# A change to a kernel

A Trainium2 kernel in Tile for eight cores. Each change is traced through the code before it is run; then its result is given, and at the end why.

## The inputs

From the reference program:

~~~python
kernel_name = 'mk_sandwich_d1_jaxref_r4_866f90'
~~~

The reference program's inputs, by name, type and shape, before any split over the cores:

~~~text
L0_attn_hidden_states: bfloat16 [8, 512, 512]
L0_attn_q_w: bfloat16 [512, 512]
L0_attn_q_b: bfloat16 [512]
L0_attn_k_w: bfloat16 [32, 512]
L0_attn_k_b: bfloat16 [32]
L0_attn_v_w: bfloat16 [32, 512]
L0_attn_v_b: bfloat16 [32]
L0_attn_o_w: bfloat16 [512, 512]
L0_attn_o_b: bfloat16 [512]
L0_ffn_router_weight: bfloat16 [8, 512]
L0_ffn_gate_up_proj: bfloat16 [8, 704, 512]
L0_ffn_down_proj: bfloat16 [8, 512, 352]
L0_ffn_sh_gate_w: bfloat16 [1408, 512]
L0_ffn_sh_up_w: bfloat16 [1408, 512]
L0_ffn_sh_down_w: bfloat16 [512, 1408]
L0_ffn_shared_gate_w: bfloat16 [1, 512]
~~~

## The kernel

This version passes the check below.

~~~python
import concourse.bass as bass
import concourse.tile as tile
from concourse import mybir
from concourse.libnrt import (
    PhysicalAddress,
    get_dma_mask_from_physical,
    logical_to_physical_core_id,
)
from concourse.masks import make_identity
FP = mybir.dt.float32
BF = mybir.dt.bfloat16
HF = mybir.dt.float16
I32 = mybir.dt.int32
U32 = mybir.dt.uint32
AF = mybir.ActivationFunctionType
OP = mybir.AluOpType
AX = mybir.AxisListType
ET = mybir.EngineType
GROUPS = [list(range(8))]
EPS = 1e-5
E_G1 = 256 + 704 + 704
E_G2 = 4 * 704
E_G3 = 3 * 512
E_G4 = 11 * 64
WARM = 12
NT = 15
def input_shard_spec():
    cores = ("core_a", "core_b", "hbm")
    return {
        "L0_attn_hidden_states": (cores, None, None),
        "L0_attn_o_w": (None, ("core_a", "core_b")),
        "L0_ffn_gate_up_proj": (cores, None, None),
        "L0_ffn_down_proj": (cores, None, None),
        "L0_ffn_sh_gate_w": (cores, None),
        "L0_ffn_sh_up_w": (cores, None),
        "L0_ffn_sh_down_w": (cores, None),
    }
SC = 64.0 / 9.0
def rstd_scaled(nc, pool, ve, n):
    y0 = pool.tile([128, n], I32, name="rs_y")
    nc.vector.tensor_scalar(y0[:], ve.bitcast(I32), -0.5, 1597463007.0, op0=OP.mult, op1=OP.add)
    y = y0[:].bitcast(FP)
    a = pool.tile([128, n], FP, name="rs_a")
    nc.vector.tensor_tensor(a[:], ve, y, op=OP.mult)
    t = pool.tile([128, n], FP, name="rs_t")
    nc.vector.tensor_tensor(t[:], a[:], y, op=OP.mult)
    w = pool.tile([128, n], FP, name="rs_w")
    nc.vector.scalar_tensor_tensor(w[:], t[:], -10.0 / 3.0, t[:], op0=OP.add, op1=OP.mult)
    r = pool.tile([128, n], FP, name="rs_r")
    nc.vector.scalar_tensor_tensor(r[:], w[:], 5.0, y, op0=OP.add, op1=OP.mult)
    return r[:]
def rstd(nc, pool, var, n):
    ve = pool.tile([128, n], FP, name="rs_v")
    nc.vector.tensor_scalar(ve[:], var, EPS, SC, op0=OP.add, op1=OP.mult)
    return rstd_scaled(nc, pool, ve[:], n)
def neg_mul(nc, pool, mean, rs, n):
    nb = pool.tile([128, n], FP, name="rs_b")
    nc.vector.scalar_tensor_tensor(nb[:], mean, -1.0, rs, op0=OP.mult, op1=OP.mult)
    return nb[:]
def sums_rstd(nc, pool, sm_, sq_, n):
    q = pool.tile([128, n], FP, name="mo_q")
    nc.vector.scalar_tensor_tensor(q[:], sm_, -SC / 512.0 / 512.0, sm_, op0=OP.mult, op1=OP.mult)
    mean = pool.tile([128, n], FP, name="mo_m")
    nc.vector.tensor_scalar(mean[:], sm_, 1.0 / 512.0, None, op0=OP.mult)
    v0 = pool.tile([128, n], FP, name="mo_v")
    nc.vector.scalar_tensor_tensor(v0[:], sq_, SC / 512.0, q[:], op0=OP.mult, op1=OP.add)
    ve = pool.tile([128, n], FP, name="mo_e")
    nc.vector.tensor_scalar(ve[:], v0[:], 0.0, EPS * SC, op0=OP.max, op1=OP.add)
    return mean[:], rstd_scaled(nc, pool, ve[:], n)
def kernel(tc: tile.TileContext, ins: dict, outs: list) -> None:
    nc = tc.nc
    out = outs[0]
    x_d = ins["L0_attn_hidden_states"]
    pid = nc.sync.partition_id()
    is0 = pid == 0
    half = pid % 2
    from contextlib import ExitStack
    with ExitStack() as es:
        P = lambda **k: es.enter_context(tc.tile_pool(**k))
        cst = P(name="cst", bufs=1)
        sm = P(name="sm", bufs=4)
        row0 = cst.tile([128, 128], BF, name="row0")
        nc.vector.memset(row0[:], 0.0)
        nc.vector.memset(row0[0:1, :], 1.0)
        ob = cst.tile([128, 512], BF, name="ob")
        nc.vector.memset(ob[:], 0.0)
        ident = cst.tile([128, 128], BF, name="ident")
        make_identity(nc, ident[:])
        x_sb = cst.tile([128, 4, 512], BF, name="x_sb")
        for t in range(2):
            nc.sync.dma_start(x_sb[:, 2 * t : 2 * t + 2, :], x_d[0, 256 * t : 256 * t + 256, :].rearrange("(t p) d -> p t d", p=128))
        rcv = P(name="rcv", bufs=1)
        g1 = rcv.tile([128, 8, E_G1], BF, name="g1")
        g2 = rcv.tile([128, 8, E_G2], BF, name="g2")
        g3 = rcv.tile([128, 8, E_G3], BF, name="g3")
        g4 = rcv.tile([128, 8, E_G4], BF, name="g4")
        act = P(name="act", bufs=1)
        as_ = ExitStack()
        A = lambda **k: as_.enter_context(tc.tile_pool(**k))
        raw = A(name="raw", bufs=1)
        qw = raw.tile([128, 4, 512], BF, name="qw")
        nc.sync.dma_start(qw[:], ins["L0_attn_q_w"].rearrange("(o p) d -> p o d", p=128))
        kvw = raw.tile([32, 2, 512], BF, name="kvw")
        nc.sync.dma_start(kvw[:, 0, :], ins["L0_attn_k_w"][:, :])
        nc.sync.dma_start(kvw[:, 1, :], ins["L0_attn_v_w"][:, :])
        kb4 = cst.tile([128, 1], BF, name="kb4")
        for j in range(4):
            nc.gpsimd.dma_start(kb4[32 * j : 32 * j + 32, :], ins["L0_attn_k_b"].rearrange("(p o) -> p o", o=1))
        qb = cst.tile([128, 4], BF, name="qb")
        with nc.allow_non_contiguous_dma(reason="bias"):
            nc.gpsimd.dma_start(qb[:], ins["L0_attn_q_b"].rearrange("(c p) -> p c", p=128))
        vb = cst.tile([128, 32], BF, name="vb")
        nc.gpsimd.dma_start(vb[:], ins["L0_attn_v_b"].rearrange("(o d) -> o d", o=1).broadcast_to([128, 32]))
        ow = raw.tile([128, 4, 128], BF, name="ow")
        for i, h in enumerate((half, 1 - half)):
            nc.sync.dma_start(ow[:, 2 * i : 2 * i + 2, :], ins["L0_attn_o_w"][bass.ds(h * 256, 256), :].rearrange("(b p) i -> p b i", p=128))
        sg1 = raw.tile([128, 2, 512], BF, name="sg1")
        sg2 = raw.tile([48, 2, 512], BF, name="sg2")
        for i, n in enumerate(["L0_ffn_sh_gate_w", "L0_ffn_sh_up_w"]):
            nc.sync.dma_start(sg1[:, i, :], ins[n][0:128, :])
            nc.sync.dma_start(sg2[:, i, :], ins[n][128:176, :])
        ge1 = raw.tile([128, 5, 512], BF, name="ge1")
        ge2 = raw.tile([64, 512], BF, name="ge2")
        nc.sync.dma_start(ge1[:], ins["L0_ffn_gate_up_proj"][0, 0:640, :].rearrange("(b p) d -> p b d", p=128))
        nc.sync.dma_start(ge2[:], ins["L0_ffn_gate_up_proj"][0, 640:704, :])
        de = raw.tile([128, 4, 352], BF, name="de")
        nc.sync.dma_start(de[:], ins["L0_ffn_down_proj"][0].rearrange("(b p) i -> p b i", p=128))
        sd = raw.tile([64, 1408], BF, name="sd")
        nc.sync.dma_start(sd[:], ins["L0_ffn_sh_down_w"][:, :])
        nc.sync.dma_start(ob[0:1, :], ins["L0_attn_o_b"].rearrange("(o d) -> o d", o=1))
        rw = raw.tile([16, 512], BF, name="rw")
        nc.sync.dma_start(rw[0:8, :], ins["L0_ffn_router_weight"][:, :])
        nc.sync.dma_start(rw[8:9, :], ins["L0_ffn_shared_gate_w"][:, :])
        identh = cst.tile([128, 128], HF, name="identh")
        nc.vector.tensor_copy(identh[:], ident[:])
        tri = cst.tile([128, 128], BF, name="tri")
        nc.gpsimd.memset(tri[:], 1.0)
        nc.gpsimd.affine_select(out=tri[:], in_=tri[:], compare_op=OP.is_ge, fill=0.0, base=0,
                                pattern=[[1, 128]], channel_multiplier=-1)
        triS = cst.tile([128, 128], BF, name="triS")
        nc.gpsimd.memset(triS[:], 1.0)
        nc.gpsimd.affine_select(out=triS[:], in_=triS[:], compare_op=OP.is_ge, fill=0.0, base=-1,
                                pattern=[[1, 128]], channel_multiplier=-1)
        ones128 = cst.tile([128, 128], BF, name="ones128")
        nc.vector.memset(ones128[:], 1.0)
        mbase = cst.tile([8, 40], BF, name="mbase")
        nc.gpsimd.memset(mbase[:, 0:32], 128.0)
        nc.gpsimd.memset(mbase[:, 32:40], 1.0)
        nc.gpsimd.affine_select(out=mbase[:, 0:32], in_=mbase[:, 0:32], compare_op=OP.is_ge, fill=0.0, base=-1,
                                pattern=[[0, 4], [1, 8]], channel_multiplier=-1)
        nc.gpsimd.affine_select(out=mbase[:, 32:40], in_=mbase[:, 32:40], compare_op=OP.is_ge, fill=0.0, base=0,
                                pattern=[[1, 8]], channel_multiplier=-1)
        thr = cst.tile([8, 4], FP, name="thr")
        nc.gpsimd.iota(thr[:], pattern=[[128, 4]], base=0, channel_multiplier=0, allow_small_or_imprecise_dtypes=True)
        jio = cst.tile([1, 16], FP, name="jio")
        nc.gpsimd.iota(jio[:], pattern=[[1, 16]], base=0, channel_multiplier=0, allow_small_or_imprecise_dtypes=True)
        zero = cst.tile([128, 512], HF, name="zero")
        nc.gpsimd.memset(zero[:], 0.0)
        dr = P(name="dr", bufs=1, space=bass.MemoryType.DRAM)
        xs_d = dr.tile([NT * 128, 512], HF, name="xs_d")
        ys_d = dr.tile([NT * 128, 512], BF, name="ys_d")
        ohs = cst.tile([128, 40], BF, name="ohs")
        nc.vector.memset(ohs[:], 0.0)
        iota8 = cst.tile([128, 8], FP, name="iota8")
        nc.gpsimd.iota(iota8[:], pattern=[[1, 8]], base=0, channel_multiplier=0,
                       allow_small_or_imprecise_dtypes=True)
        snd = A(name="snd", bufs=1)
        s1 = snd.tile([128, E_G1], BF, name="s1")
        s2 = snd.tile([128, E_G2], BF, name="s2")
        s3 = snd.tile([128, E_G3], BF, name="s3")
        s4 = snd.tile([128, E_G4], BF, name="s4")
        x2 = act.tile([128, 4, 512], FP, name="x2")
        hT = act.tile([128, 4, 512], HF, name="hT")
        ev = [0]
        def evac(o, i):
            ev[0] += 1
            if ev[0] % 3 == 5:
                nc.scalar.copy(o, i)
            else:
                nc.vector.tensor_copy(o, i)
        with as_:
            pmm = A(name="pmm", bufs=3, space=bass.MemoryType.PSUM)
            wk = A(name="wk", bufs=1)
            pp = A(name="pp", bufs=2)
            p3 = A(name="p3", bufs=3)
            at_ps = ExitStack()
            pav = at_ps.enter_context(tc.tile_pool(name="pav", bufs=1, space=bass.MemoryType.PSUM))
            psc = at_ps.enter_context(tc.tile_pool(name="psc", bufs=2, space=bass.MemoryType.PSUM))
            def mmf():
                return pmm.tile([128, 512], FP, name="mm")
            def mmb(dt=BF):
                return pmm.tile([128, 1024], dt, name="mm")
            warm = mmf()
            for i in range(WARM):
                nc.tensor.matmul(warm[:], row0[:], row0[:].unsqueeze(1).broadcast_to([128, 4, 128]), start=(i == 0), stop=(i == WARM - 1))
            wkv = wk.tile([128, 4, 160], BF, name="wkv")
            ps = mmb()
            for k in range(4):
                for i in range(2):
                    nc.tensor.transpose(ps[:, k * 64 + i * 32 : k * 64 + i * 32 + 32], kvw[:, i, k * 128 : k * 128 + 128], ident[0:32, 0:32])
            psv = ps[:, 0:256].rearrange("p (k c) -> p k c", c=64)
            nc.scalar.copy(wkv[:, :, 0:128].rearrange("p k (j c) -> p k j c", c=32),
                           psv[:, :, 0:32].unsqueeze(2).broadcast_to([128, 4, 4, 32]))
            nc.scalar.copy(wkv[:, :, 128:160], psv[:, :, 32:64])
            wq = wk.tile([128, 4, 512], BF, name="wq")
            for kk in range(2):
                ps = mmb()
                for k2 in range(2):
                    k = 2 * kk + k2
                    for o in range(4):
                        nc.tensor.transpose(ps[:, k2 * 512 + o * 128 : k2 * 512 + o * 128 + 128],
                                            qw[:, o, k * 128 : k * 128 + 128], ident[:])
                nc.scalar.copy(wq[:, 2 * kk : 2 * kk + 2, :].rearrange("p a b -> p (a b)"), ps[:])
            xn = act.tile([128, 4, 512], HF, name="xn")
            xT = wk.tile([128, 4, 512], HF, name="xT")
            st = sm.tile([128, 4, 6], FP, name="st")
            mv = sm.tile([128, 4, 2], FP, name="mv")
            for t in range(4):
                nc.vector.bn_stats(out=st[:, t, :], in_=x_sb[:, t, :])
            for t in range(4):
                nc.vector.bn_aggr(out=mv[:, t, :], in_=st[:, t, :])
            rs = rstd(nc, sm, mv[:, :, 1], 4)
            mx = wk.tile([128, 4], FP, name="mx")
            nc.gpsimd.tensor_copy(mx[:], mv[:, :, 0])
            mx2 = wk.tile([128, 4], FP, name="mx2")
            nc.gpsimd.tensor_tensor(mx2[:], mx[:], mx[:], op=OP.mult)
            nc.gpsimd.tensor_scalar(mx2[:], mx2[:], SC, None, op0=OP.mult)
            for t in range(4):
                nc.vector.tensor_scalar(xn[:, t, :], x_sb[:, t, :], mv[:, t, 0:1], rs[:, t : t + 1], op0=OP.subtract, op1=OP.mult)
                ps = mmb(HF)
                for k in range(4):
                    nc.tensor.transpose(ps[:, k * 128 : k * 128 + 128], xn[:, t, k * 128 : k * 128 + 128], identh[:])
                nc.scalar.copy(xT[:, :, t * 128 : t * 128 + 128], ps[:, 0:512].rearrange("p (a b) -> p a b", b=128))
            def shard_a(k):
                ps = mmb()
                ks = slice(k * 128, k * 128 + 128)
                for i in range(2):
                    b = 64 + i * 176
                    nc.tensor.transpose(ps[:, b : b + 128], sg1[:, i, ks], ident[:])
                    nc.tensor.transpose(ps[:, b + 128 : b + 176], sg2[:, i, ks], ident[0:48, 0:48])
                evac(s1[:, 256:1664].rearrange("p (i k c) -> p i k c", i=2, k=4)[:, :, k, :],
                     ps[:, 64:416].rearrange("p (i c) -> p i c", i=2))
            def shard_o():
                pm = mmf()
                for b in range(4):
                    nc.tensor.matmul(pm[:, 0:1], ow[:, b, :], ones128[:, 0:1], start=(b == 0), stop=(b == 3))
                om = sm.tile([128, 1], FP, name="om")
                nc.vector.tensor_scalar(om[:], pm[:, 0:1], 1.0 / 512.0, None, op0=OP.mult)
                ps = mmb()
                for b in range(2):
                    nc.tensor.transpose(ps[:, b * 128 : b * 128 + 128], ow[:, b, :], ident[:])
                nc.vector.tensor_scalar(s1[:, 0:256].bitcast(HF), ps[:, 0:256], om[:], None, op0=OP.subtract)
                bm = sm.tile([1, 1], FP, name="bm")
                nc.vector.tensor_reduce(bm[:], ob[0:1, :], op=OP.add, axis=AX.X)
                nc.vector.tensor_scalar(bm[:], bm[:], 1.0 / 512.0, None, op0=OP.mult)
                nc.vector.tensor_scalar(ob[0:1, :].bitcast(HF), ob[0:1, :], bm[:], None, op0=OP.subtract)
            def shard_b(k):
                ps = mmb()
                ks = slice(k * 128, k * 128 + 128)
                for b in range(5):
                    nc.tensor.transpose(ps[:, b * 128 : b * 128 + 128], ge1[:, b, ks], ident[:])
                nc.tensor.transpose(ps[:, 640:704], ge2[:, ks], ident[0:64, 0:64])
                evac(s2[:, k * 704 : k * 704 + 704], ps[:, 0:704])
            def shard_c(ci):
                c0 = (0, 128, 224)[ci]
                ps = mmb()
                for b in range(4):
                    nc.tensor.transpose(ps[:, b * 128 : b * 128 + 128], de[:, b, c0 : c0 + 128], ident[:])
                evac(s3[:, ci * 512 : ci * 512 + 512], ps[:, 0:512])
                if ci == 2:
                    nc.vector.memset(s3[0:32, 1024:1536], 0.0)
            def shard_d():
                ps = mmb()
                sdl = raw.tile([64, 3, 128], BF, name="sdl")
                for m in range(3):
                    nc.gpsimd.tensor_copy(sdl[:, m, :].rearrange("p (r c) -> p r c", c=16),
                                          sd[:].rearrange("p (r i) -> p r i", i=176)[:, :, 128 + 16 * m : 144 + 16 * m])
                for ck in range(11):
                    src = sd[:, 176 * ck : 176 * ck + 128] if ck < 8 else sdl[:, ck - 8, :]
                    nc.tensor.transpose(ps[:, ck * 64 : ck * 64 + 64], src, ident[0:64, 0:64])
                evac(s4[:], ps[:, 0:704])
            def router_w():
                ps = mmb()
                for k in range(4):
                    nc.tensor.transpose(ps[:, k * 16 : k * 16 + 9], rw[0:9, k * 128 : k * 128 + 128], ident[0:9, 0:9])
                evac(rT[:, :, 0:9], ps[:, 0:64].rearrange("p (a b) -> p a b", b=16)[:, :, 0:9])
            rT = act.tile([128, 4, 16], BF, name="rT")
            def evac_alt(o, i):
                ev[0] += 1
                if ev[0] % 2:
                    nc.scalar.copy(o, i)
                else:
                    nc.vector.tensor_copy(o, i)
            evac = evac_alt
            kT = wk.tile([128, 512], HF, name="kT")
            ps = mmf()
            for k in range(4):
                nc.tensor.matmul(ps[:], wkv[:, k, 0:128], xT[:, k, :], start=(k == 0), stop=(k == 3))
            nc.vector.tensor_scalar(kT[:], ps[:], kb4[:], None, op0=OP.add)
            qT = wk.tile([128, 4, 512], HF, name="qT")
            def qproj(hc):
                ps = mmf()
                for k in range(4):
                    nc.tensor.matmul(ps[:], wq[:, k, hc * 128 : hc * 128 + 128], xT[:, k, :], start=(k == 0), stop=(k == 3))
                nc.vector.tensor_scalar(qT[:, hc, :], ps[:], qb[:, hc : hc + 1], None, op0=OP.add)
            for k in range(2):
                shard_a(k)
            qproj(0)
            v1 = wk.tile([128, 4, 33], HF, name="v1")
            nc.gpsimd.memset(v1[:], 1.0)
            def vproj():
                ps = mmf()
                for t in range(4):
                    for k in range(4):
                        nc.tensor.matmul(ps[:, t * 32 : t * 32 + 32], xT[:, k, t * 128 : t * 128 + 128], wkv[:, k, 128:160],
                                         start=(k == 0), stop=(k == 3))
                nc.vector.tensor_tensor(v1[:, :, 0:32], ps[:, 0:128].rearrange("p (t c) -> p t c", c=32),
                                        vb[:].unsqueeze(1).broadcast_to([128, 4, 32]), op=OP.add)
            attnT = wk.tile([128, 4, 512], HF, name="attnT")
            sc = 32.0 ** -0.5
            coff = (0, 512, 1024, 896)
            def scores(hc, pr):
                pt = p3.tile([128, 2, 1280], BF, name="pt")
                for u, parts in enumerate((((0, 0),), ((1, 0), (3, 384)), ((2, 0),))):
                    ps = psc.tile([128, 2, 512], FP, name="ps_s")
                    w = 0
                    for c, o in parts:
                        n = 512 - 128 * c
                        for jj in range(2):
                            j = pr * 2 + jj
                            nc.tensor.matmul(ps[:, jj, o : o + n], kT[32 * j : 32 * j + 32, c * 128 : c * 128 + 128],
                                             qT[32 * j : 32 * j + 32, hc, c * 128 : 512], start=True, stop=True)
                        w = o + n
                    nc.scalar.activation(pt[:, :, u * 512 : u * 512 + w], ps[:, :, 0:w], AF.Exp, scale=sc)
                    for c, o in parts:
                        b = u * 512 + o
                        eng = nc.gpsimd if c < 2 and (hc, pr) != (3, 1) else nc.vector
                        eng.tensor_tensor(pt[:, :, b : b + 128], pt[:, :, b : b + 128],
                                          tri[:].unsqueeze(1).broadcast_to([128, 2, 128]), op=OP.mult)
                return pt
            rcs = wk.tile([128, 4, 2, 4, 2], FP, name="rcs")
            pos = {}
            ats = {}
            ones4 = row0[:].unsqueeze(1).broadcast_to([128, 4, 128])
            def fillers(o, rhs, n):
                for i in range(n):
                    nc.tensor.matmul(o, row0[:], rhs, start=(i == 0), stop=(i == n - 1))
            def av(hc, pr, pt):
                po = pav.tile([128, 512], FP, name="po")
                if (hc, pr) == (3, 0):
                    fillers(po[:], ones4, 2)
                for t in range(4):
                    for jj in range(2):
                        o = (t * 2 + jj) * 33
                        for c in range(t + 1):
                            b = coff[c] + (t - c) * 128
                            nc.tensor.matmul(po[:, o : o + 33], pt[:, jj, b : b + 128], v1[:, c, :],
                                             start=(c == 0), stop=(c == t))
                pv = po[:, 0:264].rearrange("p (t j c) -> p t j c", t=4, c=33)
                rc = rcs[:, hc, pr, :, :]
                nc.vector.reciprocal(rc, pv[:, :, :, 32])
                if pr == 0:
                    ats[hc] = pp.tile([128, 4, 128], HF, name="at")
                nc.vector.tensor_tensor(ats[hc][:, :, pr * 64 : pr * 64 + 64].rearrange("p t (j c) -> p t j c", c=32),
                                        pv[:, :, :, 0:32], rc.unsqueeze(3).broadcast_to([128, 4, 2, 32]), op=OP.mult)
            def av_out(hc):
                ps = mmb(HF)
                for t in range(4):
                    nc.tensor.transpose(ps[:, t * 128 : t * 128 + 128], ats[hc][:, t, :], identh[:])
                nc.vector.tensor_copy(attnT[:, hc, :], ps[:, 0:512])
            work = {0: [lambda: shard_a(2), lambda: shard_a(3), shard_o, vproj, lambda: qproj(1)],
                    1: [lambda: shard_b(0), lambda: shard_b(1)], 2: [lambda: qproj(2), lambda: shard_b(2)],
                    3: [lambda: shard_b(3), lambda: shard_c(0)], 4: [lambda: qproj(3), lambda: shard_c(1)],
                    5: [lambda: shard_c(2)], 6: [shard_d], 7: [router_w]}
            gs = ((g1, s1), (g2, s2), (g3, s3), (g4, s4))
            trig = {}
            with tc.collective(replica_groups=GROUPS, shared_outs=[g1[:], g2[:], g3[:], g4[:]], sems=4) as cc:
                def send(i):
                    g, s = gs[i]
                    inc = cc.remote_dma_broadcast_einops(g[:], s[:], remote_sem=cc.sems[i], repeat="R p f -> S p R f")
                    trig[i] = (cc.last_trigger, inc)
                prev = None
                for i in range(8):
                    hc, pr = i // 2, i % 2
                    pt = scores(hc, pr)
                    evac = evac_alt if i == 0 else nc.vector.tensor_copy
                    for f in work[i]:
                        f()
                    if prev is not None:
                        av(*prev)
                    if i in (3, 5, 7):
                        av_out(hc - 1)
                    if i in (0, 3, 5, 6):
                        send((0, 3, 5, 6).index(i))
                    prev = (hc, pr, pt)
                av(*prev)
                for i in range(4):
                    cc.wait_inc(cc.sems[i], trig[i][1], acquire=[gs[i][0][:]])
            nc.sync.dma_start(xs_d[:, :].rearrange("(j p) d -> p j d", p=128), zero[:].unsqueeze(1).broadcast_to([128, NT, 512]))
            at_ps.close()
            pl_ = A(name="pl_", bufs=1, space=bass.MemoryType.PSUM, reuse_waits="tile")
            pop = A(name="pop", bufs=1, space=bass.MemoryType.PSUM, reuse_waits="tile")
            pos_ = [pop.tile([128, 512], FP, name="po%d" % t) for t in range(4)]
            def opart(t, ks):
                for k in ks:
                    nc.tensor.matmul(pos_[t][:], attnT[:, k, t * 128 : t * 128 + 128], g1[:, 2 * k : 2 * k + 2, 0:256].bitcast(HF), start=(k == 0), stop=(k == 3))
                if 0 in ks:
                    nc.tensor.matmul(pos_[t][:], row0[:], ob[:].bitcast(HF), start=False, stop=False)
            for t in range(4):
                opart(t, (0, 1, 2))
            av_out(3)
            for t in range(4):
                opart(t, (3,))
            hn = xn
            lg = act.tile([128, 4, 16], FP, name="lg")
            sq = wk.tile([128, 2, 4], FP, name="sq")
            junk0 = pp.tile([128, 512], BF, name="at")
            junk = pp.tile([128, 512], BF, name="at")
            for t in range(4):
                if t % 2 == 0:
                    nc.scalar.activation((junk if t else junk0)[:], pos_[t][:], AF.Square, accum_out=sq[:, 0, t : t + 1])
                else:
                    st = sm.tile([128, 6], FP, name="st")
                    nc.vector.bn_stats(out=st[:], in_=pos_[t][:])
                    mv = sm.tile([128, 2], FP, name="mv")
                    nc.vector.bn_aggr(out=mv[:], in_=st[:])
                    nc.vector.tensor_scalar(sq[:, 0, t : t + 1], mv[:, 1:2], 512.0, None, op0=OP.mult)
            fillers(pl_.tile([128, 512], FP, name="pl")[:], junk0[:], 8)
            for g in range(2):
                gs = slice(2 * g, 2 * g + 2)
                ve = sm.tile([128, 2], FP, name="ve1")
                nc.vector.tensor_scalar(ve[:], sq[:, 0, gs], SC / 512.0, EPS * SC, op0=OP.mult, op1=OP.add)
                rs = rstd_scaled(nc, sm, ve[:], 2)
                for u in range(2):
                    t = 2 * g + u
                    nc.vector.scalar_tensor_tensor(x2[:, t, :], pos_[t][:], rs[:, u : u + 1], x_sb[:, t, :], op0=OP.mult, op1=OP.add)
                    jk = junk if t else junk0
                    nc.scalar.activation(jk[:], x2[:, t, :], AF.Square, accum_out=sq[:, 1, t : t + 1])
                    if t == 0:
                        fillers(pl_.tile([128, 512], FP, name="pl")[:], junk0[:], 6)
                    if t == 3:
                        fillers(pl_.tile([128, 512], FP, name="pl")[:], junk[:], 3)
            def logits(t):
                pl = pl_.tile([128, 512], FP, name="pl")
                for k in range(4):
                    nc.tensor.matmul(pl[:, 0:9], hT[:, k, t * 128 : t * 128 + 128], rT[:, k, 0:9], start=(k == 0), stop=(k == 3))
                nc.vector.tensor_copy(lg[:, t, 0:9], pl[:, 0:9])
            for g in range(2):
                gs = slice(2 * g, 2 * g + 2)
                ve = sm.tile([128, 2], FP, name="ve2")
                nc.vector.scalar_tensor_tensor(ve[:], sq[:, 1, gs], SC / 512.0, mx2[:, gs], op0=OP.mult, op1=OP.subtract)
                nc.vector.tensor_scalar(ve[:], ve[:], 0.0, EPS * SC, op0=OP.max, op1=OP.add)
                rs = rstd_scaled(nc, sm, ve[:], 2)
                nb = neg_mul(nc, sm, mx[:, gs], rs, 2)
                for u in range(2):
                    t = 2 * g + u
                    ts = slice(t * 128, t * 128 + 128)
                    if u == 0:
                        nc.vector.tensor_scalar(hn[:, t, :], x2[:, t, :], mx[:, t : t + 1], rs[:, u : u + 1], op0=OP.subtract, op1=OP.mult)
                    else:
                        nc.scalar.activation(hn[:, t, :], x2[:, t, :], AF.Identity, scale=rs[:, u : u + 1], bias=nb[:, u : u + 1])
                    pb = mmb(HF)
                    for k in range(4):
                        nc.tensor.transpose(pb[:, k * 128 : k * 128 + 128], hn[:, t, k * 128 : k * 128 + 128], identh[:])
                    (nc.vector.tensor_copy if t % 3 else nc.scalar.copy)(hT[:, :, ts], pb[:, 0:512].rearrange("p (a b) -> p a b", b=128))
                    if t > 0:
                        logits(t - 1)
                    if t == 1:
                        fillers(pl_.tile([128, 512], FP, name="pl")[:], hn[:, 1, :], 1)
            logits(3)
        pg = P(name="pg", bufs=2, space=bass.MemoryType.PSUM, reuse_waits="tile")
        py = P(name="py", bufs=2, space=bass.MemoryType.PSUM, reuse_waits="tile")
        pt_ = P(name="pt_", bufs=2, space=bass.MemoryType.PSUM, reuse_waits="tile")
        top = act.tile([128, 4, 8], FP, name="top")
        idx = act.tile([128, 4, 8], U32, name="idx")
        idf = act.tile([128, 4, 2], FP, name="idf")
        for t in range(4):
            nc.vector.max(out=top[:, t, :], in_=lg[:, t, 0:8])
        for t in range(4):
            nc.vector.max_index(out=idx[:, t, :], in_max=top[:, t, :], in_values=lg[:, t, 0:8])
        nc.vector.tensor_copy(idf[:], idx[:, :, 0:2])
        oh = act.tile([128, 2, 4, 8], FP, name="oh")
        for w in range(2):
            nc.vector.tensor_tensor(oh[:, w], iota8[:].unsqueeze(1).broadcast_to([128, 4, 8]),
                                    idf[:, :, w : w + 1].broadcast_to([128, 4, 8]), op=OP.is_equal)
        nc.vector.tensor_tensor(ohs[:, 0:32], oh[:, 0].rearrange("p a b -> p (a b)"), oh[:, 1].rearrange("p a b -> p (a b)"), op=OP.add)
        pr = py.tile([128, 512], FP, name="pyt")
        pcn = pt_.tile([128, 512], FP, name="pb")
        for t in range(4):
            nc.tensor.matmul(pcn[0:8, 0:128], ohs[:, t * 8 : t * 8 + 8], ones128[:], start=(t == 0), stop=(t == 3))
        nc.tensor.matmul(pr[:, 0:40], triS[:], ohs[:], start=True, stop=False, skip_group_check=True)
        for t in range(3):
            nc.tensor.matmul(pr[:, 8 * t + 8 : 32], ones128[:],
                             ohs[:, 8 * t : 8 * t + 8].unsqueeze(1).broadcast_to([128, 3 - t, 8]),
                             start=False, stop=False, skip_group_check=True)
        tl = act.tile([8, 4, 128], BF, name="tl")
        nc.vector.tensor_tensor(tl[:], pcn[0:8, 0:128].unsqueeze(1).broadcast_to([8, 4, 128]),
                                thr[:].unsqueeze(2).broadcast_to([8, 4, 128]), op=OP.is_gt)
        for t in range(4):
            nc.tensor.matmul(pr[:, 0:40], tl[:, t, :], mbase[:], start=False, stop=(t == 3), skip_group_check=True)
        ohp = act.tile([128, 2, 4, 8], FP, name="ohp")
        nc.vector.tensor_tensor(ohp[:].rearrange("p w t e -> p w (t e)"), oh[:].rearrange("p w t e -> p w (t e)"),
                                pr[:, 0:32].unsqueeze(1).broadcast_to([128, 2, 32]), op=OP.mult)
        slf = act.tile([128, 2, 4], FP, name="slf")
        nc.vector.tensor_reduce(slf[:], ohp[:], op=OP.add, axis=AX.X)
        slot = act.tile([128, 2, 4], U32, name="slot")
        nc.vector.tensor_copy(slot[:], slf[:])
        ej = act.tile([1, NT, 8], FP, name="ej")
        nc.vector.tensor_tensor(ej[:], jio[:, 0:NT].unsqueeze(2).broadcast_to([1, NT, 8]),
                                pr[0:1, 32:40].unsqueeze(1).broadcast_to([1, NT, 8]), op=OP.is_ge)
        ejf = act.tile([1, NT], FP, name="ejf")
        nc.vector.tensor_reduce(ejf[:], ej[:], op=OP.add, axis=AX.X)
        eji = act.tile([1, 16], I32, name="eji")
        nc.vector.tensor_scalar(eji[:, 0:NT], ejf[:], 7.0, None, op0=OP.min)
        th = act.tile([128, 2, 4], FP, name="th")
        nc.vector.tensor_tensor(th[:, 0, :], top[:, :, 0], top[:, :, 1], op=OP.subtract)
        nc.vector.tensor_copy(th[:, 1, :], lg[:, :, 8])
        nc.scalar.activation(th[:], th[:], AF.Tanh, scale=0.5)
        nc.vector.tensor_scalar(th[:], th[:], 0.5, 0.5, op0=OP.mult, op1=OP.add)
        w1 = th[:, 0, :]
        sgt = th[:, 1, :]
        w2 = act.tile([128, 4], FP, name="w2")
        nc.vector.tensor_scalar(w2[:], w1, -1.0, 1.0, op0=OP.mult, op1=OP.add)
        scat = []
        for w in range(2):
            for t in range(4):
                i = nc.gpsimd.indirect_dma_start(out=xs_d[:, :], out_offset=bass.IndirectOffsetOnAxis(ap=slot[:, w, t : t + 1], axis=0),
                                                 in_=hn[:, t, :], in_offset=None)
                for o in scat:
                    tc.declare_no_dep(i.ins, o.ins, reason="every slot index is used once")
                scat.append(i)
        ff = P(name="ff", bufs=3, reuse_waits="tile")
        fz = P(name="fz", bufs=2, reuse_waits="tile")
        fa = P(name="fa", bufs=1, reuse_waits="tile")
        dg = fa.tile([128, 2, 4, 128], HF, name="dg")
        x2h = fa.tile([128, 4, 512], HF, name="x2h")
        hs = fa.tile([128, 11, 512], BF, name="hs")
        gl = fa.tile([128, 8, 3, 128], BF, name="gl")
        for q in range(8):
            b = 256 + q * 176 + 128
            nc.gpsimd.tensor_copy(gl[:, q].rearrange("p m (r c) -> p m r c", c=16),
                                  g1[:, :, b : b + 48].rearrange("p r (m c) -> p m r c", c=16))
        for t in range(4):
            nc.gpsimd.tensor_scalar(dg[:, 0, t, :], ident[:], w1[:, t : t + 1], None, op0=OP.mult)
            nc.gpsimd.tensor_scalar(dg[:, 1, t, :], ident[:], w2[:, t : t + 1], None, op0=OP.mult)
            nc.gpsimd.tensor_copy(x2h[:, t, :], x2[:, t, :])
        xs = fa.tile([128, NT, 512], HF, name="xs")
        for j0, j1 in ((0, 2), (2, 6), (6, NT)):
            i = nc.sync.dma_start(xs[:, j0:j1, :], xs_d[j0 * 128 : j1 * 128, :].rearrange("(j p) d -> p j d", p=128))
            for o in scat:
                tc.add_manual_dep(i.ins, o.ins.name, mybir.DependencyInfo(mybir.DependencyClass.Sync, mybir.DependencyReason.DATA),
                                  reason="rows of every scatter")
        def gate_l(ck, k, up):
            b = 256 + up * 704 + k * 176
            if ck < 8:
                return g1[:, ck, b : b + 128]
            return gl[:, up * 4 + k, ck - 8, :]
        for ck in range(11):
            pgt = pg.tile([128, 512], FP, name="pgt")
            put = pg.tile([128, 512], FP, name="put")
            for k in range(4):
                nc.tensor.matmul(pgt[:], gate_l(ck, k, 0), hT[:, k, :], start=(k == 0), stop=(k == 3))
            for k in range(4):
                nc.tensor.matmul(put[:], gate_l(ck, k, 1), hT[:, k, :], start=(k == 0), stop=(k == 3))
            sl = ff.tile([128, 512], BF, name="sl")
            nc.scalar.activation(sl[:], pgt[:], AF.Silu)
            nc.vector.tensor_tensor(hs[:, ck, :], put[:], sl[:], op=OP.mult)
        eid = []
        for j in range(0, NT, 4):
            n = min(4, NT - j)
            _, v = nc.values_load_multi_w_load_instructions(eji[0:1, j : j + n], engines=[ET.PE], min_val=0, max_val=7,
                                                              skip_runtime_bounds_check_because="a count of at most 8 compares, clamped to 7")
            eid += list(v)
        def xpose(j):
            pb = pt_.tile([128, 1024], HF, name="pb")
            for k in range(4):
                nc.tensor.transpose(pb[:, k * 128 : k * 128 + 128], xs[:, j, k * 128 : k * 128 + 128], identh[:])
            xt = ff.tile([128, 4, 128], HF, name="xt")
            nc.scalar.copy(xt[:].rearrange("p a b -> p (a b)"), pb[:, 0:512])
            return xt
        def down(j, he):
            pb = pt_.tile([128, 1024], BF, name="pb")
            for ci, c0 in enumerate((0, 128, 224)):
                nc.tensor.transpose(pb[:, ci * 128 : ci * 128 + 128], he[:, c0 : c0 + 128], ident[:])
            heT = ff.tile([128, 384], BF, name="heT")
            nc.vector.tensor_copy(heT[:], pb[:, 0:384])
            pyt = py.tile([128, 512], FP, name="pyt")
            ge_ = g3[:, bass.ds(eid[j], 1), :].rearrange("p a b -> p (a b)")
            for ci in range(3):
                nc.tensor.matmul(pyt[:], heT[:, ci * 128 : ci * 128 + 128], ge_[:, ci * 512 : ci * 512 + 512],
                                 start=(ci == 0), stop=(ci == 2))
            yt = ff.tile([128, 512], BF, name="yt")
            nc.scalar.copy(yt[:], pyt[:])
            nc.sync.dma_start(ys_d[j * 128 : j * 128 + 128, :], yt[:])
        xts = {0: xpose(0), 1: xpose(1)}
        hes = {}
        for j in range(NT):
            pgt = pg.tile([128, 512], FP, name="pgt")
            put = pg.tile([128, 512], FP, name="put")
            xt = xts.pop(j)
            gu = g2[:, bass.ds(eid[j], 1), :].rearrange("p a b -> p (a b)")
            for k in range(4):
                nc.tensor.matmul(pgt[:, 0:352], xt[:, k, :], gu[:, k * 704 : k * 704 + 352], start=(k == 0), stop=(k == 3))
            for k in range(4):
                nc.tensor.matmul(put[:, 0:352], xt[:, k, :], gu[:, k * 704 + 352 : k * 704 + 704], start=(k == 0), stop=(k == 3))
            sl = ff.tile([128, 512], BF, name="sl")
            nc.scalar.activation(sl[:, 0:352], pgt[:, 0:352], AF.Silu)
            he = ff.tile([128, 352], BF, name="he")
            nc.vector.tensor_tensor(he[:], put[:, 0:352], sl[:, 0:352], op=OP.mult)
            hes[j] = he
            if j + 2 < NT:
                xts[j + 2] = xpose(j + 2)
            if j > 0:
                down(j - 1, hes.pop(j - 1))
        down(NT - 1, hes.pop(NT - 1))
        yg = fa.tile([128, 2, 4, 512], BF, name="yg")
        for t in range(4):
            for w in range(2):
                nc.gpsimd.indirect_dma_start(out=yg[:, w, t, :], out_offset=None, in_=ys_d[:, :],
                                             in_offset=bass.IndirectOffsetOnAxis(ap=slot[:, w, t : t + 1], axis=0))
        orc = g2[:].rearrange("p r f -> p (r f)")[:, 0 : 8 * 2048].rearrange("p (r t f) -> p r t f", r=8, t=4)
        osb = fa.tile([128, 4, 512], BF, name="osb")
        def final(t):
            ts = slice(t * 128, t * 128 + 128)
            pyt = pg.tile([128, 512], FP, name="pgt") if t % 2 == 0 else pg.tile([128, 512], FP, name="put")
            for ck in range(11):
                nc.tensor.matmul(pyt[:], hs[:, ck, ts], g4[:, :, ck * 64 : ck * 64 + 64], start=(ck == 0), stop=(ck == 10))
            pyr = py.tile([128, 512], FP, name="pyt")
            for w in range(2):
                nc.tensor.matmul(pyr[:], dg[:, w, t, :], yg[:, w, t, :], start=(w == 0), stop=(w == 1))
            sp = fz.tile([128, 512], FP, name="z")
            nc.scalar.activation(sp[:], pyt[:], AF.Copy, scale=sgt[:, t : t + 1])
            z = fz.tile([128, 512], FP, name="z2")
            zs = sm.tile([128, 2], FP, name="zs")
            nc.vector.scalar_tensor_tensor(z[:], pyr[:], 1.0, sp[:], op0=OP.mult, op1=OP.add, accum_out=zs[:, 0:1])
            jk = ff.tile([128, 512], BF, name="sl")
            nc.scalar.activation(jk[:], z[:], AF.Square, accum_out=zs[:, 1:2])
            mean, rs = sums_rstd(nc, sm, zs[:, 0:1], zs[:, 1:2], 1)
            nb = neg_mul(nc, sm, mean, rs, 1)
            zn = fz.tile([128, 512], HF, name="zn")
            nc.scalar.activation(zn[:], z[:], AF.Identity, scale=rs, bias=nb)
            nc.vector.tensor_tensor(osb[:, t, :], zn[:], x2h[:, t, :], op=OP.add)
        with tc.collective(replica_groups=GROUPS, shared_outs=[orc], sems=4) as cc:
            cc.wait_entry_barrier(synchronizes=[orc])
            for t in range(4):
                final(t)
                nc.sync.dma_start(out[0, t * 128 : t * 128 + 128, :], osb[:, t, :], cond=is0)
                for arm in tc.SwitchCoreId([ET.Pool]):
                    rank = arm.logical % 8
                    base = arm.logical - rank
                    dst = logical_to_physical_core_id(base, arm.node_id_4)
                    pa = PhysicalAddress.from_phys(dst, node_id=arm.node_id_4)
                    if rank == 0:
                        total = sum(bin(get_dma_mask_from_physical(logical_to_physical_core_id(base + r, arm.node_id_4), dst)).count("1")
                                    for r in range(1, 8))
                        cc.wait_inc(cc.sems[t], total, acquire=[orc[:, :, t, :]], block_collective=True)
                    else:
                        mask = get_dma_mask_from_physical(arm.pa.phys, dst)
                        cc.remote_dma(orc[:, rank, t, :], osb[:, t, :], remote_sem=cc.sems[t], pid=pa.pnc, routing_id=pa.rid,
                                      dma_engine_mask=mask)
                nc.sync.dma_start(out[1:8, t * 128 : t * 128 + 128, :].rearrange("r p d -> p r d"), orc[:, 1:8, t, :], cond=is0)
~~~

## The check

Each version is built for the chip and then run in the instruction-level simulator with its race detector on. The run must end, and the outputs must be finite and agree with the reference within bounds. A version can fail by a data race, a semaphore race, a deadlock, NaN or inf, wrong values, a read of memory that it has not written, or a refusal by the build. The simulator fills memory that was never written with NaN and refuses most reads of bytes that still belong to an earlier tile. Tile gives a tile its slot at its first write; tiles of one tag take their slots in the order in which the code first writes them, while other ready work may be reordered; a deadlock over slots is found when the kernel is built.

## Change 1, to the kernel above

~~~diff
--- before.py
+++ after.py
@@ -406,68 +406,129 @@
                     nc.tensor.matmul(pos_[t][:], attnT[:, k, t * 128 : t * 128 + 128], g1[:, 2 * k : 2 * k + 2, 0:256].bitcast(HF), start=(k == 0), stop=(k == 3))
                 if 0 in ks:
                     nc.tensor.matmul(pos_[t][:], row0[:], ob[:].bitcast(HF), start=False, stop=False)
-            for t in range(4):
-                opart(t, (0, 1, 2))
-            av_out(3)
-            for t in range(4):
-                opart(t, (3,))
             hn = xn
             lg = act.tile([128, 4, 16], FP, name="lg")
             sq = wk.tile([128, 2, 4], FP, name="sq")
-            junk0 = pp.tile([128, 512], BF, name="at")
-            junk = pp.tile([128, 512], BF, name="at")
-            for t in range(4):
-                if t % 2 == 0:
-                    nc.scalar.activation((junk if t else junk0)[:], pos_[t][:], AF.Square, accum_out=sq[:, 0, t : t + 1])
-                else:
-                    st = sm.tile([128, 6], FP, name="st")
-                    nc.vector.bn_stats(out=st[:], in_=pos_[t][:])
-                    mv = sm.tile([128, 2], FP, name="mv")
-                    nc.vector.bn_aggr(out=mv[:], in_=st[:])
-                    nc.vector.tensor_scalar(sq[:, 0, t : t + 1], mv[:, 1:2], 512.0, None, op0=OP.mult)
-            fillers(pl_.tile([128, 512], FP, name="pl")[:], junk0[:], 8)
-            for g in range(2):
-                gs = slice(2 * g, 2 * g + 2)
-                ve = sm.tile([128, 2], FP, name="ve1")
-                nc.vector.tensor_scalar(ve[:], sq[:, 0, gs], SC / 512.0, EPS * SC, op0=OP.mult, op1=OP.add)
-                rs = rstd_scaled(nc, sm, ve[:], 2)
-                for u in range(2):
-                    t = 2 * g + u
-                    nc.vector.scalar_tensor_tensor(x2[:, t, :], pos_[t][:], rs[:, u : u + 1], x_sb[:, t, :], op0=OP.mult, op1=OP.add)
-                    jk = junk if t else junk0
-                    nc.scalar.activation(jk[:], x2[:, t, :], AF.Square, accum_out=sq[:, 1, t : t + 1])
-                    if t == 0:
-                        fillers(pl_.tile([128, 512], FP, name="pl")[:], junk0[:], 6)
-                    if t == 3:
-                        fillers(pl_.tile([128, 512], FP, name="pl")[:], junk[:], 3)
+            cl = wk.tile([128, 64], FP, name="cl")
+            okc = wk.tile([128, 64], BF, name="okc")
+            rcf = rcs[:].rearrange("p a b c d -> p (a b c d)")
+            nc.gpsimd.tensor_scalar(cl[:], rcf, 1e-30, 1e30, op0=OP.max, op1=OP.min)
+            nc.gpsimd.tensor_tensor(okc[:], cl[:], rcf, op=OP.is_equal)
+            flag = wk.tile([1, 1], I32, name="flag")
+            def check():
+                pl = pl_.tile([128, 512], FP, name="pl")
+                nc.tensor.matmul(pl[0:1, 0:64], ones128[:, 0:1], okc[:], start=True, stop=True)
+                cnt = sm.tile([1, 1], FP, name="cnt")
+                nc.scalar.activation(cl[0:1, :], pl[0:1, 0:64], AF.Copy, accum_out=cnt[:])
+                nc.vector.tensor_scalar(flag[:], cnt[:], 8191.5, None, op0=OP.is_lt)
             def logits(t):
                 pl = pl_.tile([128, 512], FP, name="pl")
                 for k in range(4):
                     nc.tensor.matmul(pl[:, 0:9], hT[:, k, t * 128 : t * 128 + 128], rT[:, k, 0:9], start=(k == 0), stop=(k == 3))
                 nc.vector.tensor_copy(lg[:, t, 0:9], pl[:, 0:9])
-            for g in range(2):
-                gs = slice(2 * g, 2 * g + 2)
-                ve = sm.tile([128, 2], FP, name="ve2")
-                nc.vector.scalar_tensor_tensor(ve[:], sq[:, 1, gs], SC / 512.0, mx2[:, gs], op0=OP.mult, op1=OP.subtract)
-                nc.vector.tensor_scalar(ve[:], ve[:], 0.0, EPS * SC, op0=OP.max, op1=OP.add)
-                rs = rstd_scaled(nc, sm, ve[:], 2)
-                nb = neg_mul(nc, sm, mx[:, gs], rs, 2)
-                for u in range(2):
-                    t = 2 * g + u
-                    ts = slice(t * 128, t * 128 + 128)
-                    if u == 0:
-                        nc.vector.tensor_scalar(hn[:, t, :], x2[:, t, :], mx[:, t : t + 1], rs[:, u : u + 1], op0=OP.subtract, op1=OP.mult)
+            def mid(fast):
+                if fast:
+                    for t in range(4):
+                        opart(t, (0, 1, 2))
+                    av_out(3)
+                    for t in range(4):
+                        opart(t, (3,))
+                else:
+                    for t in range(4):
+                        opart(t, (0, 1, 2, 3))
+                junk0 = pp.tile([128, 512], BF, name="at")
+                junk = pp.tile([128, 512], BF, name="at")
+                for t in range(4):
+                    if t % 2 == 0:
+                        nc.scalar.activation((junk if t else junk0)[:], pos_[t][:], AF.Square, accum_out=sq[:, 0, t : t + 1])
                     else:
-                        nc.scalar.activation(hn[:, t, :], x2[:, t, :], AF.Identity, scale=rs[:, u : u + 1], bias=nb[:, u : u + 1])
-                    pb = mmb(HF)
-                    for k in range(4):
-                        nc.tensor.transpose(pb[:, k * 128 : k * 128 + 128], hn[:, t, k * 128 : k * 128 + 128], identh[:])
-                    (nc.vector.tensor_copy if t % 3 else nc.scalar.copy)(hT[:, :, ts], pb[:, 0:512].rearrange("p (a b) -> p a b", b=128))
-                    if t > 0:
-                        logits(t - 1)
-                    if t == 1:
-                        fillers(pl_.tile([128, 512], FP, name="pl")[:], hn[:, 1, :], 1)
-            logits(3)
+                        st = sm.tile([128, 6], FP, name="st")
+                        nc.vector.bn_stats(out=st[:], in_=pos_[t][:])
+                        mv = sm.tile([128, 2], FP, name="mv")
+                        nc.vector.bn_aggr(out=mv[:], in_=st[:])
+                        nc.vector.tensor_scalar(sq[:, 0, t : t + 1], mv[:, 1:2], 512.0, None, op0=OP.mult)
+                if fast:
+                    fillers(pl_.tile([128, 512], FP, name="pl")[:], junk0[:], 8)
+                    check()
+                for g in range(2):
+                    gs = slice(2 * g, 2 * g + 2)
+                    ve = sm.tile([128, 2], FP, name="ve1")
+                    nc.vector.tensor_scalar(ve[:], sq[:, 0, gs], SC / 512.0, EPS * SC, op0=OP.mult, op1=OP.add)
+                    rs = rstd_scaled(nc, sm, ve[:], 2)
+                    for u in range(2):
+                        t = 2 * g + u
+                        nc.vector.scalar_tensor_tensor(x2[:, t, :], pos_[t][:], rs[:, u : u + 1], x_sb[:, t, :], op0=OP.mult, op1=OP.add)
+                        jk = junk if t else junk0
+                        nc.scalar.activation(jk[:], x2[:, t, :], AF.Square, accum_out=sq[:, 1, t : t + 1])
+                        if t == 0 and fast:
+                            fillers(pl_.tile([128, 512], FP, name="pl")[:], junk0[:], 6)
+                        if t == 3 and fast:
+                            fillers(pl_.tile([128, 512], FP, name="pl")[:], junk[:], 3)
+                for g in range(2):
+                    gs = slice(2 * g, 2 * g + 2)
+                    ve = sm.tile([128, 2], FP, name="ve2")
+                    nc.vector.scalar_tensor_tensor(ve[:], sq[:, 1, gs], SC / 512.0, mx2[:, gs], op0=OP.mult, op1=OP.subtract)
+                    nc.vector.tensor_scalar(ve[:], ve[:], 0.0, EPS * SC, op0=OP.max, op1=OP.add)
+                    rs = rstd_scaled(nc, sm, ve[:], 2)
+                    nb = neg_mul(nc, sm, mx[:, gs], rs, 2)
+                    for u in range(2):
+                        t = 2 * g + u
+                        ts = slice(t * 128, t * 128 + 128)
+                        if u == 0:
+                            nc.vector.tensor_scalar(hn[:, t, :], x2[:, t, :], mx[:, t : t + 1], rs[:, u : u + 1], op0=OP.subtract, op1=OP.mult)
+                        else:
+                            nc.scalar.activation(hn[:, t, :], x2[:, t, :], AF.Identity, scale=rs[:, u : u + 1], bias=nb[:, u : u + 1])
+                        pb = mmb(HF)
+                        for k in range(4):
+                            nc.tensor.transpose(pb[:, k * 128 : k * 128 + 128], hn[:, t, k * 128 : k * 128 + 128], identh[:])
+                        (nc.vector.tensor_copy if t % 3 else nc.scalar.copy)(hT[:, :, ts], pb[:, 0:512].rearrange("p (a b) -> p a b", b=128))
+                        if t == 3 and fast:
+                            fillers(pl_.tile([128, 512], FP, name="pl")[:], hn[:, 3, :], 2)
+                        if t > 0:
+                            logits(t - 1)
+                        if t in (1, 3) and fast:
+                            fillers(pl_.tile([128, 512], FP, name="pl")[:], hn[:, t, :], 1 if t == 1 else 2)
+                logits(3)
+            def slow_attention():
+                pm = mmb()
+                nc.tensor.transpose(pm[:, 0:128], tri[:], ident[:])
+                neg = x2[:, 3, 0:128]
+                nc.vector.tensor_scalar(neg, pm[:, 0:128], 1e30, -1e30, op0=OP.mult, op1=OP.add)
+                for hc in range(4):
+                    at = pp.tile([128, 4, 128], HF, name="at")
+                    for j in range(4):
+                        js = slice(32 * j, 32 * j + 32)
+                        for t in range(4):
+                            n = t * 128 + 128
+                            ps = mmf()
+                            nc.tensor.matmul(ps[:, 0:n], qT[js, hc, n - 128 : n], kT[js, 0:n], start=True, stop=True)
+                            s_ = x2[:, t % 3, 0:n]
+                            if t:
+                                nc.vector.tensor_copy(s_[:, 0 : n - 128], ps[:, 0 : n - 128])
+                            nc.vector.tensor_tensor(s_[:, n - 128 : n], ps[:, n - 128 : n], neg, op=OP.add)
+                            m = sm.tile([128, 3], FP, name="m_")
+                            nc.vector.tensor_reduce(m[:, 0:1], s_, op=OP.max, axis=AX.X)
+                            nc.vector.tensor_scalar(m[:, 1:2], m[:, 0:1], -sc, None, op0=OP.mult)
+                            nc.scalar.activation(hn[:, t, 0:n], s_, AF.Exp, scale=sc, bias=m[:, 1:2], accum_out=m[:, 2:3])
+                            nc.vector.reciprocal(m[:, 2:3], m[:, 2:3])
+                            pb = mmb(HF)
+                            for c in range(t + 1):
+                                nc.tensor.transpose(pb[:, c * 128 : c * 128 + 128], hn[:, t, c * 128 : c * 128 + 128], identh[:])
+                            nc.scalar.copy(hT[:, t, 0:n], pb[:, 0:n])
+                            po = mmf()
+                            for c in range(t + 1):
+                                nc.tensor.matmul(po[:, 0:32], hT[:, t, c * 128 : c * 128 + 128], v1[:, c, 0:32], start=(c == 0), stop=(c == t))
+                            nc.vector.tensor_scalar(at[:, t, js], po[:, 0:32], m[:, 2:3], None, op0=OP.mult)
+                    ps = mmb(HF)
+                    for t in range(4):
+                        nc.tensor.transpose(ps[:, t * 128 : t * 128 + 128], at[:, t, :], identh[:])
+                    nc.vector.tensor_copy(attnT[:, hc, :], ps[:, 0:512])
+            mid(True)
+            bad = nc.values_load(flag[0:1, 0:1], engines=[ET.PE, ET.Activation, ET.DVE], min_val=0, max_val=1,
+                                 skip_runtime_bounds_check_because="the result of a comparison")
+            with tc.If(bad == 1):
+                slow_attention()
+                mid(False)
         pg = P(name="pg", bufs=2, space=bass.MemoryType.PSUM, reuse_waits="tile")
         py = P(name="py", bufs=2, space=bass.MemoryType.PSUM, reuse_waits="tile")
         pt_ = P(name="pt_", bufs=2, space=bass.MemoryType.PSUM, reuse_waits="tile")
~~~

### Trace

1. Hunk, in order.
 - The `opart` calls and `av_out(3)` move into `mid(fast)`.
 - New `wk` tiles: `cl` [128,64] FP, `okc` [128,64] BF, `flag` [1,1] I32. Two gpsimd ops read `rcs`.
 - `check()` takes a `pl` slot and an `sm` tile `cnt`.
 - `mid` wraps the old body, with fillers only when `fast`. Two new fillers are added at t=3, around `logits(2)`.
 - `slow_attention()` uses tags `mm`, `at`, `m_` and rewrites x2, hn, hT and attnT.
 - `values_load` reads `flag` on PE, Activation and DVE. `tc.If(bad == 1)` holds the slow path and `mid(False)`.

2. Is all of `rcs` written before the new read? Its shape is [128,4,2,4,2], so the flattened view is 64 columns. `av` writes `rcs[:, hc, pr, :, :]` for eight pairs (0,0)..(3,1), eight columns each, and the last comes from `av(*prev)` after the loop. All 64 columns precede `rcf` in code order. Tile tracks the dependency, and no op on Pool touches PSUM.

3. What does the flag become? `cl = min(max(rc,1e-30),1e30)`, and `okc` is 1 where that equals `rc`. Each row sum is a sum of exps of scaled scores of normalised data, and a finite reciprocal of ordinary size equals its own clamp exactly. The ones matmul gives 128 in each of 64 columns, so the accumulator gives 8192. `is_lt 8191.5` yields 0. The product 1·1 is exact in BF, and the sums are exact in fp32. On the checked inputs the branch is therefore skipped, unless a score is extreme.

4. `check()` operands: lhsT `ones128[:, 0:1]` is [128,1] and rhs is [128,64], so the output is `pl[0:1,0:64]`, one bank. ScalarE reads PSUM and writes SBUF `cl[0:1,:]`, 64 elements both sides. `cl` was read by the Pool compare first; that is a write-after-read between engines on a tracked tile, so Tile gives it a semaphore. `cnt` is fp32, so there is no low-precision accumulator. VectorE converts a comparison to I32, a legal output dtype.

5. The `pl` slot has bufs=1. First writes in code order: filler(8), check, filler(6), filler(3), logits(0), filler(1 on hn[:,1]), logits(1), filler(2 on hn[:,3]), logits(2), filler(2), logits(3). Could a later one hold something an earlier one needs? The check's matmul needs only `okc`, which depends on attention. Each logits needs hT slices made from pmm banks, not from pl. hn[:,3,:] is written before its transposes. There is no cycle, and each read of a pl bank precedes the next writer through the release.

6. The `at` tag has bufs=2. ats[2] is last read by `av_out(2)` at i=7, so junk0 takes its slot. junk waits for `av_out(3)`, which is written earlier in `mid(True)`. junk's first write is the Square at t=2, after `opart(t,(3,))`. This is the earlier order. In the branch, four `at` tiles and then two junks rotate through slots released by earlier tiles. The readers of `at` (the transposes) come before the next but one. No cycle.

7. PSUM: pmm 3 + pl_ 1 + pop 4 = 8 banks, as before. In `slow_attention` each t uses ps, pb, po, three `mm` slots, each read before its reuse.

8. Branch operands. PE, ScalarE and VectorE are the only engines used: no gpsimd call and no DMA lies inside `mid(False)` or `slow_attention`, so the three loaded registers cover the body. `tri` transposes from BF into a BF PSUM tile. `tensor_tensor` has one PSUM input. `qT[js]` and `kT[js]` start at the same 32-row group. For t=3, s_ uses x2[:,0], and x2[:,3] keeps `neg`.

9. In `opart(t,(0,1,2,3))` the k=3 matmul carries stop=True and then `row0 × ob` follows with start=False, stop=False. Does that lose the bias? The PSUM page of the Trainium skill says the last-matmul flag has no observable effect, so it adds where bits are set. The simulator does not execute this at flag 0. Whether a builder check looks at this order is not shown in the printed lines.

10. Names: inside `mid`, `gs`, `rs`, `st`, `mv` are locals. `send` used the outer tuple `gs` and has finished. `sc`, `tri`, `v1`, `mx`, `mx2` are bound before the call. `hn`, `x2`, `hT` are fully written by `mid(True)`, so a skipped branch leaves no unwritten bytes for the scatter, the gates or `x2h`.

11. Space, in bytes per partition, each slot rounded to 32: cst 8128, rcv 107520, act 19328 (2560 of it first used after `as_`), raw 24832, snd 13440, wk 19328, pp 2048, p3 15360, sm 2560. The passing sum is 212544 against 212992 (208 KiB, given only as approximate). The change adds 416 in wk and 256 in sm, giving 213216, over by 224. Does that decide it? The 2560 bytes of act and 640 of sm (mo_*, zs) are first written after `as_` has closed. If those bytes are not live with raw and p3, the peak is about 210016 and fits. Unrounded, the small tags shrink by more than 224 as well. The printed lines do not show which counting holds, so this remains a risk and not a finding.

12. After `as_`, ff 13632 + fz 10240 + fa 51200 with the outer pools gave 212608. The two sm tags make 212864, which is below 212992.

13. Weighing. No race or slot cycle was found, and the data path at flag 0 computes the same values as before. The riskiest new access is the branch's rewrite of x2, hn and hT; the line that closes it is `tc.If(bad == 1)`, with bad = 0 and every tile already written by `mid(True)`. The chief remaining doubt is a refusal over space. The forecast is a pass.

Verdict before the run: it passes the check (chance of passing: 66 in 100).

### Result

The version was refused by the build.

~~~text
AssertionError: tensor_tensor on nc.gpsimd: is_equal with in0 dt.float32, in1 dt.float32 and out dt.bfloat16 has no Pool-engine datapath: with a floating-point out the Pool engine runs only pow, or add, subtract and mult on floating-point inputs (neuron-cc: NCC_IBIR766 "the Pool engine only supports pow/add/subtract/mult for float TensorTensor", or NCC_IXCG966 / NCC_IXCG083 when in0 is a 32- or 64-bit integer); use nc.vector.tensor_tensor
~~~

## Trying a fix

The message refuses a `tensor_tensor` on `nc.gpsimd`: `is_equal` with in0 and in1 float32 and out bfloat16. With a floating-point output the Pool engine runs only pow, or add, subtract and mult. The change adds exactly one such call, `nc.gpsimd.tensor_tensor(okc[:], cl[:], rcf, op=OP.is_equal)`: `cl` is FP, `rcf` is the flattened view of the FP tile `rcs`, and `okc` is BF. The `nc.gpsimd.tensor_scalar` clamp stands one line earlier and is not what the message names. The repair has to keep the 1 or 0 in `okc` for the ones matmul, so the comparison moves to VectorE, as the message advises. Another dtype for `okc` is no match for its BF partner `ones128`. The other Pool `tensor_tensor` calls all use `OP.mult`, and `is_lt` for `flag` is already on VectorE.

~~~diff
--- before.py
+++ after.py
@@ -414,5 +414,5 @@
             rcf = rcs[:].rearrange("p a b c d -> p (a b c d)")
             nc.gpsimd.tensor_scalar(cl[:], rcf, 1e-30, 1e30, op0=OP.max, op1=OP.min)
-            nc.gpsimd.tensor_tensor(okc[:], cl[:], rcf, op=OP.is_equal)
+            nc.vector.tensor_tensor(okc[:], cl[:], rcf, op=OP.is_equal)
             flag = wk.tile([1, 1], I32, name="flag")
             def check():
~~~

VectorE already runs `is_equal` in this kernel, and both inputs are SBUF tiles that start at partition 0. Tile orders the compare after the Pool clamp and before the ScalarE write of `cl`, so no race is expected, and no bytes are added. The first refusal may have hidden others: the space total of step 11, the matmul after `stop=True` in `mid(False)`, or slots inside `tc.If`. Those doubts hold the chance near even. Chance of passing: 58 in 100.

The patched version was refused by the build.

~~~text
ValueError: Not enough space for pool "p3" with 15 kb per partition, max_allocated=0 in MemoryType.SB. There was 14.625 kb per partition left
Pool allocated at kernel.py:99
~~~

### A second try, on top of the first

The first refusal is gone: its cause and patch held, and it had hidden this one. Pool `p3` asks 3 × 5120 bytes, the message's 15 kb; 14.625 kb is left, so 384 bytes are missing. The change adds 416 to `wk` (`cl` 256, `okc` 128, `flag` 32) and 256 to `sm`: the names `cnt` and `m_`, four slots of 32 each. Step 11 counts 197856 below `p3`, so the ceiling is likely 212832; then the later total of 212864 in step 12 is over by 32. A repair must free 384 here and 32 after `as_`. The clamp can live in `lg`, also 64 floats wide and unwritten until `logits(0)`. `cnt` and `m_` can take the names `bm` and `om`, used only in `shard_o`. That frees 512, and 256 of it lasts.

~~~diff
--- before.py
+++ after.py
@@ -410,14 +410,14 @@
             lg = act.tile([128, 4, 16], FP, name="lg")
             sq = wk.tile([128, 2, 4], FP, name="sq")
-            cl = wk.tile([128, 64], FP, name="cl")
+            cl = lg[:].rearrange("p a b -> p (a b)")
             okc = wk.tile([128, 64], BF, name="okc")
             rcf = rcs[:].rearrange("p a b c d -> p (a b c d)")
-            nc.gpsimd.tensor_scalar(cl[:], rcf, 1e-30, 1e30, op0=OP.max, op1=OP.min)
-            nc.vector.tensor_tensor(okc[:], cl[:], rcf, op=OP.is_equal)
+            nc.gpsimd.tensor_scalar(cl, rcf, 1e-30, 1e30, op0=OP.max, op1=OP.min)
+            nc.vector.tensor_tensor(okc[:], cl, rcf, op=OP.is_equal)
             flag = wk.tile([1, 1], I32, name="flag")
             def check():
                 pl = pl_.tile([128, 512], FP, name="pl")
                 nc.tensor.matmul(pl[0:1, 0:64], ones128[:, 0:1], okc[:], start=True, stop=True)
-                cnt = sm.tile([1, 1], FP, name="cnt")
+                cnt = sm.tile([1, 1], FP, name="bm")
                 nc.scalar.activation(cl[0:1, :], pl[0:1, 0:64], AF.Copy, accum_out=cnt[:])
                 nc.vector.tensor_scalar(flag[:], cnt[:], 8191.5, None, op0=OP.is_lt)
@@ -507,5 +507,5 @@
                                 nc.vector.tensor_copy(s_[:, 0 : n - 128], ps[:, 0 : n - 128])
                             nc.vector.tensor_tensor(s_[:, n - 128 : n], ps[:, n - 128 : n], neg, op=OP.add)
-                            m = sm.tile([128, 3], FP, name="m_")
+                            m = sm.tile([128, 3], FP, name="om")
                             nc.vector.tensor_reduce(m[:, 0:1], s_, op=OP.max, axis=AX.X)
                             nc.vector.tensor_scalar(m[:, 1:2], m[:, 0:1], -sc, None, op0=OP.mult)
~~~

The peak with `p3` falls to 212704 and the later one to 212608, both below 212832. `check()` uses `lg` before `logits(0)` in code order, so Tile orders the overwrite, and the columns read later are rewritten. The `om` and `bm` slots hold nothing live, and 12 bytes fit a padded slot. What remains is a fault that the space refusal hid: slots inside `tc.If`, or the matmul after `stop=True` in `mid(False)`. Chance of passing: 67 in 100.

The patched version passed the check.

The run confirms that the VectorE compare and the freed bytes together pass; the patched version was not run on a chip. The first try's "Another dtype for `okc` is no match" is false for fp16: fp16 `xT` already multiplies BF `wkv`. The patch cures the faults for the check and keeps the whole change. By step 3 the branch is skipped, so its values stay untested.

## Why change 1 failed

The operation rule comes from the message and depends on engine, operation and dtypes, whatever the values or schedule. The kernel before the change kept to it: each Pool `tensor_tensor` was a mult, and `oh`, `tl` and `ej` compared on `nc.vector`. The Pool `tensor_scalar` with max and min stays, and that version passed.

The second refusal shows the space rule: a pool must fit whole beside the pools still open when it is allocated, every tag at its padded size times `bufs`, even where a tile is first written later. With that count the earlier kernel's 212544 leaves 288 bytes under the likely ceiling, which is what let `p3` in.

On a chip. The build refuses this version, so no program exists and nothing reaches a chip.

The trace in hindsight. Step 2 reached the faulty instruction and stopped short: what it says is true, but "no op on Pool touches PSUM" tests the memory and assumes the operation. Step 3 then worked out `okc` as though the compare could be issued. The compares through `tensor_tensor` on `nc.vector`, beside mult alone on `nc.gpsimd`, were a prompt to doubt and not a proof.

Step 11 added up the bytes correctly and named a real second fault, but left it a risk. Its two ways out, bytes of `act` and `sm` not yet live and unrounded small tags, are not borne out: the shortage of 384 agrees with the full rounded count and a ceiling 160 below its 212992. By that ceiling the 212864 of step 12 would not have fitted either. Step 9's doubt about the order of `stop` in `opart(t, (0, 1, 2, 3))` was no build fault: the patched version leaves it alone and passed.

To carry over. When a change adds a `tensor_tensor` on `nc.gpsimd`, check its operation and dtypes as well as its memory: with a floating-point output the Pool engine takes only pow, or add, subtract and mult on floating-point inputs, so a compare belongs on `nc.vector`. When it adds tiles, count every open pool in full, rounded, and treat a total over an approximate limit as a likely refusal.
